# Activation loads and output stores moved to the Scalar engine's DMA queue, with the Sync queue reduced to start-up loads and a compact transpose loop

A Trainium2 kernel in raw Bass, reviewed for correctness before it was run.

## The reference

~~~python
import numpy as np
import jax
import jax.numpy as jnp
def _softmax(x, axis=-1):
    return jax.nn.softmax(x, axis=axis)
def _gelu(x):
    return jax.nn.gelu(x, approximate=True)
def _silu(x):
    return jax.nn.silu(x)
def _sigmoid(x):
    return jax.nn.sigmoid(x)
def _layernorm(x, axis=-1, eps=1e-5):
    m = jnp.mean(x, axis=axis, keepdims=True)
    v = jnp.var(x, axis=axis, keepdims=True)
    return (x - m) / jnp.sqrt(v + eps)
def _scatter_add(tgt, idx, src, axis=0):
    return tgt.at[idx].add(src)
def _segment_sum(src, seg, n):
    return jax.ops.segment_sum(src, seg, n)
kernel_name = 'mk_adj_resnorm_d1_adj_512_f7b6cd'
def setup_inputs(seed: int = 0):
    np.random.seed(seed)
    _w = jnp.asarray
    def _rec_inputs():
        import jax
        import jax.numpy as jnp
        _gk = jax.random.key(seed)
        x = 7.34e-05 + 1 * jax.random.normal(jax.random.fold_in(_gk, 1), (16, 1024, 512), jnp.float32)
        _a = jax.random.bernoulli(jax.random.fold_in(_gk, 2), 0.03125, (1024, 1024))
        _a = jnp.logical_or(_a, jnp.swapaxes(_a, -1, -2))
        _a = jnp.logical_or(_a, jnp.eye(1024, dtype=bool))
        _af = _a.astype(jnp.float32)
        adj = _af
        return x, adj
    x, adj = _rec_inputs()
    def _L0_gnn_setup():
        import jax, jax.numpy as jnp
        import numpy as np
        B, N, D, H = (16, 1025, 512, 8)
        LN_EPS = 1e-05
        def _make_mask(key, n):
            n_proto = n - 1
            adj = jax.random.bernoulli(key, 0.03, (n_proto, n_proto)).astype(jnp.float32)
            adj = jnp.clip(adj + adj.T + jnp.eye(n_proto, dtype=jnp.float32), 0.0, 1.0)
            mask = jnp.zeros((n, n), dtype=jnp.float32)
            mask = mask.at[0, :].set(1.0).at[:, 0].set(1.0)
            mask = mask.at[1:, 1:].set(adj)
            return mask
        key = jax.random.key(seed)
        ks = jax.random.split(key, 7)
        s = 1.0 / np.sqrt(D)
        return {'x': jax.random.normal(ks[0], (B, N, D), dtype=jnp.float32), 'w_qkv': jax.random.uniform(ks[1], (D, 3 * D), dtype=jnp.float32, minval=-s, maxval=s), 'w_proj': jax.random.uniform(ks[2], (D, D), dtype=jnp.float32, minval=-s, maxval=s), 'b_proj': jnp.zeros((D,), dtype=jnp.float32), 'ln_gamma': jnp.ones((D,), dtype=jnp.float32), 'ln_beta': jnp.zeros((D,), dtype=jnp.float32), 'attn_mask': _make_mask(ks[3], N)}
    _L0_gnn_all = _L0_gnn_setup()
    _L0_gnn_in = {k: v for k, v in _L0_gnn_all.items() if k in ('w_qkv', 'w_proj', 'b_proj', 'ln_gamma', 'ln_beta', )}
    del _L0_gnn_all
    return {
        "x": x,
        "adj": adj,
        "L0_gnn_w_qkv": _L0_gnn_in["w_qkv"],
        "L0_gnn_w_proj": _L0_gnn_in["w_proj"],
        "L0_gnn_b_proj": _L0_gnn_in["b_proj"],
        "L0_gnn_ln_gamma": _L0_gnn_in["ln_gamma"],
        "L0_gnn_ln_beta": _L0_gnn_in["ln_beta"],
    }
def reference(x, adj, L0_gnn_w_qkv, L0_gnn_w_proj, L0_gnn_b_proj, L0_gnn_ln_gamma, L0_gnn_ln_beta):
    import jax
    import jax.numpy as jnp
    def _L0_gnn_ref(x, w_qkv, w_proj, b_proj, ln_gamma, ln_beta, attn_mask):
        import jax, jax.numpy as jnp
        import numpy as np
        B, N, D, H = (16, 1025, 512, 8)
        LN_EPS = 1e-05
        def _make_mask(key, n):
            n_proto = n - 1
            adj = jax.random.bernoulli(key, 0.03, (n_proto, n_proto)).astype(jnp.float32)
            adj = jnp.clip(adj + adj.T + jnp.eye(n_proto, dtype=jnp.float32), 0.0, 1.0)
            mask = jnp.zeros((n, n), dtype=jnp.float32)
            mask = mask.at[0, :].set(1.0).at[:, 0].set(1.0)
            mask = mask.at[1:, 1:].set(adj)
            return mask
        b, n, d = x.shape
        hd = d // H
        scale = hd ** (-0.5)
        qkv = (x @ w_qkv).reshape(b, n, 3, H, hd).transpose(2, 0, 3, 1, 4)
        q, k, v = (qkv[0], qkv[1], qkv[2])
        attn = jnp.einsum('bhnd,bhmd->bhnm', q, k) * scale
        attn = jnp.where(attn_mask[None, None] == 0, -jnp.inf, attn)
        attn = jax.nn.softmax(attn, axis=-1)
        o = jnp.einsum('bhnm,bhmd->bhnd', attn, v).transpose(0, 2, 1, 3).reshape(b, n, d)
        o = o @ w_proj + b_proj
        mu = jnp.mean(o, axis=-1, keepdims=True)
        var = jnp.mean(jnp.square(o - mu), axis=-1, keepdims=True)
        ln = (o - mu) * jax.lax.rsqrt(var + LN_EPS) * ln_gamma + ln_beta
        return o + ln
    x = _layernorm(x + _L0_gnn_ref(x, L0_gnn_w_qkv, L0_gnn_w_proj, L0_gnn_b_proj, L0_gnn_ln_gamma, L0_gnn_ln_beta, adj), axis=-1)
    return x
_drawn_inputs = setup_inputs
def setup_inputs(seed=0):
    import zlib
    import numpy as np
    out = dict(_drawn_inputs(seed))
    spreads = {'L0_gnn_b_proj': (0.0, 0.1), 'L0_gnn_ln_gamma': (1.0, 0.2), 'L0_gnn_ln_beta': (0.0, 0.1)}
    factors = {}
    for name, (base, spread) in spreads.items():
        noise = np.random.default_rng([zlib.crc32(name.encode()), seed]).standard_normal(out[name].shape)
        drawn = base * np.exp(spread * noise) if base else spread * noise
        out[name] = jnp.asarray(drawn.astype(out[name].dtype))
    for name, factor in factors.items():
        out[name] = (out[name] * factor).astype(out[name].dtype)
    return out
~~~

## The kernel before

This version passed the check below.

~~~python
from contextlib import ExitStack
import concourse.bass as bass
from concourse import mybir
F32, F16, BF16 = mybir.dt.float32, mybir.dt.float16, mybir.dt.bfloat16
ALU = mybir.AluOpType
ACT = mybir.ActivationFunctionType
P = 128
B, N, D, H = 16, 1024, 512, 8
HD = D // H
T = N // P
KC = D // P
CH = 512
PAIRS = H // 2
UNITS = PAIRS * T
HEADS = 2 * UNITS
QUARTERS = 4
SLOTS = UNITS * QUARTERS
RING = 4
WSCALE = 256.0
UNSCALE = 1.0 / WSCALE
SCALE = HD ** -0.5
NEG = -1.0e30
EPS = 1e-5
BIAS_LO = 32
NXT, CUR, PRV = "next", "current", "previous"
ORDER = [
    ("QK", 4, CUR), ("QK", 5, CUR), ("QK", 6, CUR), ("OT", 7, PRV), ("PJ", 0, PRV), ("QK", 7, CUR),
    ("PJ", 1, PRV), ("PJ", 2, PRV), ("QK", 8, CUR), ("PJ", 3, PRV), ("QK", 9, CUR), ("OT", 0, CUR),
    ("PJ", 4, PRV), ("QK", 10, CUR), ("PJ", 5, PRV), ("QK", 11, CUR), ("PJ", 6, PRV), ("PJ", 7, PRV),
    ("QK", 12, CUR), ("OT", 1, CUR), ("QK", 13, CUR), ("QK", 14, CUR), ("OT", 2, CUR), ("QK", 15, CUR),
    ("OT", 3, CUR), ("XT", 0, NXT), ("XT", 1, NXT), ("V", 0, NXT), ("V", 1, NXT), ("XT", 2, NXT),
    ("XT", 3, NXT), ("XT", 4, NXT), ("XT", 5, NXT), ("OT", 4, CUR), ("V", 2, NXT), ("XT", 6, NXT),
    ("XT", 7, NXT), ("V", 3, NXT), ("QK", 0, NXT), ("V", 4, NXT), ("QK", 1, NXT), ("OT", 5, CUR),
    ("V", 5, NXT), ("QK", 2, NXT), ("V", 6, NXT), ("QK", 3, NXT), ("OT", 6, CUR), ("V", 7, NXT),
]
MATMULS = {"XT": KC, "OT": T // 2, "QK": 3 * KC, "V": 3 * KC, "PJ": 3 * KC + 1}
COST = {"XT": 5, "OT": 5, "QK": 9, "V": 9, "PJ": 9}
def items_by_slot():
    items = [(t, i) for t in ORDER for i in range(MATMULS[t[0]])]
    total = sum(COST[t[0]] for t, _ in items)
    slots, spent = [[] for _ in range(SLOTS)], 0
    for t, i in items:
        slots[spent * SLOTS // total].append((t, i))
        spent += COST[t[0]]
    return slots
ITEMS = items_by_slot()
END_SLOT = {t: s for s in range(SLOTS) for t, i in ITEMS[s] if i == MATMULS[t[0]] - 1}
PJ_UNIT = [END_SLOT[("PJ", t, PRV)] // QUARTERS for t in range(T)]
def active(b, whose):
    if not isinstance(b, int):
        return True
    return {NXT: -1 <= b < B - 1, CUR: 0 <= b < B, PRV: 1 <= b <= B}[whose]
def turn_numbers(b, vector_only):
    def listed(body):
        return [t for t in ORDER if active(body, t[2]) and not (vector_only and t[0] == "PJ")]
    if isinstance(b, int):
        before = sum(len(listed(x)) for x in range(-1, b))
        return {t: (before, i) for i, t in enumerate(listed(b))}
    full = [t for t in ORDER if not (vector_only and t[0] == "PJ")]
    before = b * len(full) + (len(listed(-1)) + len(listed(0)) - len(full))
    return {t: (before, i) for i, t in enumerate(full)}
def plus(pair, k):
    return pair[0] + (pair[1] + k)
def parity(b, turn):
    before, i = turn_numbers(b if isinstance(b, int) else 1, False)[turn]
    return (before + i) % 2
def slot_items(b, s):
    return [(t, i) for t, i in ITEMS[s] if active(b, t[2])]
def turns_ended(b, s, later):
    found = []
    for t in ORDER:
        at = END_SLOT[t] + later
        body = b - 1 if at >= SLOTS else b
        if at % SLOTS == s and active(body, t[2]):
            found.append((body, t))
    return found
def owner(b, whose):
    return {NXT: b + 1, CUR: b, PRV: b - 1}[whose]
def is_batch(b):
    return not isinstance(b, int) or 0 <= b < B
def unit_before(b, u, back):
    return (b, u - back) if u >= back else (b - 1, u - back + UNITS)
def wait(eng, sem, value):
    if isinstance(value, int) and value <= 0:
        return
    eng.wait_ge(sem, value)
def wait_alone(eng, sem, value):
    if isinstance(value, int) and value <= 0:
        return
    eng.wait_ge(sem, value)
    eng.nop(nofuse=True)
def attention_block(nc, x, adj, w_qkv, w_proj, b_proj, gamma, beta, out):
    x_pairs = x.rearrange("b (t two p) d -> (b t) p two d", two=2, p=P)
    out_pairs = out.rearrange("b (t two p) d -> (b t) p two d", two=2, p=P)
    with ExitStack() as ctx:
        def sb(name, shape, dt):
            return ctx.enter_context(nc.sbuf_tensor(name, shape, dt))
        def sem(name):
            return ctx.enter_context(nc.semaphore(name))
        def sems(name, n):
            return [sem(f"{name}{i}") for i in range(n)]
        mask_q = sb("mask_q", [P, T, N], BF16)
        w_hi = sb("w_hi", [P, KC, 3 * D], F16)
        w_lo = sb("w_lo", [P, KC, 3 * D], F16)
        wp_hi = sb("wp_hi", [P, KC, D], F16)
        wp_lo = sb("wp_lo", [P, KC, D], F16)
        xt_hi = sb("xt_hi", [P, KC, N], F16)
        xt_lo = sb("xt_lo", [P, KC, N], F16)
        x_nat = sb("x_nat", [P, 4, D], F32)
        qk_hi = sb("qk_hi", [P, 2, 2, N], F16)
        qk_lo = sb("qk_lo", [P, 2, 2, N], F16)
        KEYS, QUERIES = 0, 1
        v_both = sb("v_both", [P, 2, T, H, 2 * HD], F16)
        p32 = sb("p32", [P, RING, N], F32)
        p_hi = sb("p_hi", [P, RING, N], F16)
        p_lo = sb("p_lo", [P, RING, N], F16)
        pt_hi = sb("pt_hi", [P, RING, T, P], F16)
        pt_lo = sb("pt_lo", [P, RING, T, P], F16)
        o_pair = sb("o_pair", [P, 2, T, P], F32)
        ot_hi = sb("ot_hi", [P, KC, N], F16)
        ot_lo = sb("ot_lo", [P, KC, N], F16)
        row_min = sb("row_min", [P, RING], F32)
        row_sum = sb("row_sum", [P, 2 * RING], F32)
        recip = sb("recip", [P, 2, 2], F32)
        y = sb("y", [P, 2, D], F32)
        ln_t = sb("ln_t", [P, D], F32)
        stats = sb("stats", [P, 2, 6], F32)
        mv = sb("mv", [P, 2, 3], F32)
        norm = sb("norm", [P, 2], F32)
        minus_half = sb("minus_half", [P, 1], F32)
        gamma_b = sb("gamma_b", [P, D], F32)
        beta_b = sb("beta_b", [P, D], F32)
        ones = sb("ones", [P, P], F16)
        bias_rows = sb("bias_rows", [P, D], F16)
        ident = sb("ident", [P, P], F32)
        staging = v_both[:, :, :, :, :].rearrange("p a t h d -> p (a t h d)").bitcast(F32)
        w_in = staging[:, 0:KC * 3 * D].rearrange("p (k n) -> p k n", k=KC)
        wp_in = ot_lo[:, :, :].rearrange("p k n -> p (k n)").bitcast(F32).rearrange("p (k n) -> p k n", k=KC)
        adj_in = o_pair[:, :, :, :].rearrange("p a t n -> p a (t n)")
        def pb(name, banks):
            return ctx.enter_context(nc.psum_tensor(name, [P, banks * CH], F32))
        scores = [pb("scores_a", 2), pb("scores_b", 2)]
        pv_bank = [pb(f"pv_bank{i}", 1) for i in range(2)]
        side = [pb(f"side{i}", 1) for i in range(2)]
        w_loaded, wp_loaded, const_loaded = sem("w_loaded"), sem("wp_loaded"), sem("const_loaded")
        adj_loaded = sems("adj_loaded", 2)
        ident_zero, ident_ready, half_set = sem("ident_zero"), sem("ident_ready"), sem("half_set")
        bias_ready, bias_zero = sem("bias_ready"), sem("bias_zero")
        w_hi_ready, w_ready, mask_ready = sem("w_hi_ready"), sem("w_ready"), sem("mask_ready")
        x_loaded, stored = sems("x_loaded", 2), sems("stored", 2)
        s_ready, min_done, exp_done = sem("s_ready"), sem("min_done"), sem("exp_done")
        hi_done, lo_done = sem("hi_done"), sem("lo_done")
        hi_turned, lo_turned = sems("hi_turned", RING), sems("lo_turned", RING)
        pv_done, recip_done, o_done = sem("pv_done"), sem("recip_done"), sem("o_done")
        side_ready, side_act, side_dve = sem("side_ready"), sem("side_act"), sem("side_dve")
        xr_biased, sum1_done, sum2_done = sem("xr_biased"), sem("sum1_done"), sem("sum2_done")
        stat_a, stat_b = sem("stat_a"), sem("stat_b")
        sigma_a, sigma_b = sem("sigma_a"), sem("sigma_b")
        scaled_done, out_ready = sem("scaled_done"), sem("out_ready")
        block = ctx.enter_context(nc.Block())
        def bodies(eng, body):
            body(-1, 1)
            body(0, 0)
            with eng.Fori(1, B - 2, 2) as b:
                body(b, 1)
                body(b + 1, 0)
            body(B - 1, 1)
            body(B, 0)
        def first(b):
            return isinstance(b, int) and b < 0
        def head(b, u, ab):
            return b * HEADS + (2 * u + ab)
        def turned(b, u, ab):
            return b * (16 * HEADS // RING) + 16 * ((2 * u + ab) // RING)
        def x_count(b, kind, k):
            if isinstance(b, int) and b <= 0:
                return (b + 1) * 32 + 16 * (k + 1)
            if isinstance(b, int) and b == B:
                return b * 64 - 32 + 16 * (k + 1)
            return b * 64 + ((0 if kind == "LN" else 32) + 16 * (k + 1))
        def tiles_before(b):
            return b * T - T
        @block.sync
        def _(sp):
            def load_for_xt(b, tp):
                if not active(b, NXT):
                    return
                if tp >= 2:
                    wait_alone(sp, side_ready, plus(turn_numbers(b, False)[("XT", 2 * tp - 3, NXT)], 1))
                elif active(b, PRV):
                    wait_alone(sp, stored[tp], b * 32)
                elif b == 0:
                    wait_alone(sp, side_ready, plus(turn_numbers(-1, False)[("XT", 2 * tp + 5, NXT)], 1))
                sp.dma_start(x_nat[:, 2 * (tp % 2):2 * (tp % 2) + 2, :], x_pairs[(b + 1) * (T // 2) + tp, :, :, :]
                             ).then_inc(x_loaded[tp % 2], 16)
            def load_for_ln(b, tp):
                if not active(b, PRV):
                    return
                if tp >= 2:
                    wait_alone(sp, stored[tp % 2], b * 32 - 16)
                elif isinstance(b, int) and b == B:
                    wait_alone(sp, stored[tp], (B - 1) * 32)
                else:
                    wait_alone(sp, side_ready, plus(turn_numbers(b - 1, False)[("XT", 2 * tp + 5, NXT)], 1))
                sp.dma_start(x_nat[:, 2 * (tp % 2):2 * (tp % 2) + 2, :], x_pairs[(b - 1) * (T // 2) + tp, :, :, :]
                             ).then_inc(x_loaded[tp % 2], 16)
            def store(b, tp):
                if not active(b, PRV):
                    return
                wait_alone(sp, out_ready, tiles_before(b) + (2 * tp + 2))
                sp.dma_start(out_pairs[(b - 1) * (T // 2) + tp, :, :, :], x_nat[:, 2 * (tp % 2):2 * (tp % 2) + 2, :]
                             ).then_inc(stored[tp % 2], 16)
            load_for_xt(-1, 0)
            load_for_xt(-1, 1)
            for kc in range(KC):
                sp.dma_start(w_in[:, kc, :], w_qkv[kc * P:(kc + 1) * P, :]).then_inc(w_loaded, 16)
            for t in range(2):
                sp.dma_start(adj_in[:, t, :], adj[t * P:(t + 1) * P, :]).then_inc(adj_loaded[t], 16)
            load_for_xt(-1, 2)
            load_for_xt(-1, 3)
            for kc in range(KC):
                sp.dma_start(wp_in[:, kc, :], w_proj[kc * P:(kc + 1) * P, :]).then_inc(wp_loaded, 16)
            for dst, src in ((gamma_b, gamma), (beta_b, beta)):
                sp.dma_start(dst[:, :], src.rearrange("(o n) -> o n", o=1).broadcast_to([P, D])).then_inc(const_loaded, 16)
            for row in (0, BIAS_LO):
                sp.dma_start(ln_t[row:row + 1, :], b_proj.rearrange("(o n) -> o n", o=1)).then_inc(const_loaded, 16)
            for t in range(2, T):
                sp.wait_ge(mask_ready, t - 1)
                sp.dma_start(adj_in[:, t % 2, :], adj[t * P:(t + 1) * P, :]).then_inc(adj_loaded[t % 2], 16)
            def turn_hi(b, u, ab):
                slot = (2 * u + ab) % RING
                wait_alone(sp, hi_done, head(b, u, ab) + 1)
                wait_alone(sp, pv_done, head(b, u, ab) - (RING - 1))
                sp.dma_start_transpose(pt_hi[:, slot, :, :], p_hi[:, slot, :]).then_inc(hi_turned[slot], 16)
            def turn_lo(b, u, ab):
                slot = (2 * u + ab) % RING
                wait_alone(sp, lo_done, head(b, u, ab) + 1)
                sp.dma_start_transpose(pt_lo[:, slot, :, :], p_lo[:, slot, :]).then_inc(lo_turned[slot], 16)
            def body(b, par):
                for u in range(UNITS):
                    ub, uk = unit_before(b, u, 1)
                    if is_batch(ub):
                        for ab in range(2):
                            turn_hi(ub, uk, ab)
                    for tp in range(T // 2):
                        if u == (0, 1)[tp] if tp < 2 else u == PJ_UNIT[2 * tp - 3] + 4:
                            load_for_ln(b, tp)
                        if u == (PJ_UNIT[2 * tp + 1] + 4):
                            store(b, tp)
                    if is_batch(ub):
                        for ab in range(2):
                            turn_lo(ub, uk, ab)
                    if not first(b):
                        for tp, at in ((0, PJ_UNIT[5] + 5), (1, PJ_UNIT[7] + 4),
                                       (2, END_SLOT[("XT", 1, NXT)] // QUARTERS + 1),
                                       (3, END_SLOT[("XT", 3, NXT)] // QUARTERS + 1)):
                            if u == at:
                                load_for_xt(b, tp)
            bodies(sp, body)
            for i in range(2):
                sp.wait_ge(stored[i], 16 * B * T // 4)
        @block.tensor
        def _(pe):
            pe.wait_ge(ident_ready, 1)
            def side_matmul(b, turn, i):
                kind, idx, whose = turn
                bank = side[parity(b, turn)]
                batch = owner(b, whose)
                if i == 0:
                    number = turn_numbers(b, False)[turn]
                    wait(pe, side_act, plus(number, -1))
                    all_turns = list(turn_numbers(b, False))
                    at = all_turns.index(turn)
                    before = len([t for t in all_turns[:at] if t[0] != "PJ"])
                    behind = 0 if at and all_turns[at - 1][0] == "PJ" else 1
                    base = next(iter(turn_numbers(b, True).values()))[0]
                    wait(pe, side_dve, base + (before - behind))
                k, part = min(i // 3, KC - 1), i % 3
                if kind == "XT":
                    if i == 0 and idx % 2 == 0:
                        pe.wait_ge(x_loaded[idx // 2 % 2], x_count(b, "XT", idx // 4))
                    mm = nc.tensor.transpose(bank[:, i * P:(i + 1) * P], x_nat[:, idx % 4, i * P:(i + 1) * P], ident[:, :])
                elif kind == "OT":
                    pair, half = idx // 2, idx % 2
                    if i == 0:
                        pe.wait_ge(o_done, batch * UNITS + (8 * pair + 4 * half + 4))
                    mm = nc.tensor.transpose(bank[:, i * P:(i + 1) * P], o_pair[:, pair % 2, half * 4 + i, :], ident[:, :])
                elif kind == "QK":
                    if i == 0 and idx == 0:
                        pe.wait_ge(side_dve, plus(turn_numbers(b, True)[("XT", T - 1, NXT)], 1))
                    g = idx % 4
                    col = (idx // 4) * P + (D if g < 2 else 0)
                    w = (w_hi, w_hi, w_lo)[part]
                    xt = (xt_hi, xt_lo, xt_hi)[part]
                    mm = nc.tensor.matmul(bank[:, :], w[:, k, col:col + P], xt[:, k, (g % 2) * CH:(g % 2 + 1) * CH],
                                          start=(i == 0), stop=(i == 3 * KC - 1))
                else:
                    if kind == "V":
                        rows, w, cols = (xt_hi, xt_lo, xt_hi)[part], (w_hi, w_hi, w_lo)[part], slice(2 * D, 3 * D)
                        if i == 0:
                            if first(b) and idx == 0:
                                pe.wait_ge(w_ready, 2 * KC)
                            pe.wait_ge(side_dve, plus(turn_numbers(b, True)[("XT", idx, NXT)], 1))
                    else:
                        rows, w, cols = (ot_hi, ot_lo, ot_hi)[part], (wp_hi, wp_hi, wp_lo)[part], slice(0, D)
                        if i == 0 and idx == 0:
                            pe.wait_ge(side_dve, plus(turn_numbers(b, True)[("OT", 7, PRV)], 1))
                    if i < 3 * KC:
                        mm = nc.tensor.matmul(bank[:, :], rows[:, k, idx * P:(idx + 1) * P], w[:, k, cols],
                                              start=(i == 0), stop=(i == MATMULS[kind] - 1))
                    else:
                        mm = nc.tensor.matmul(bank[:, :], ones[:, :], bias_rows[:, :], start=False, stop=True)
                if i == MATMULS[kind] - 1:
                    mm.then_inc(side_ready, 1)
            def unit_scores(b, u):
                pair, qt = u // T, u % T
                sl = pair % 2
                made_in = b - 1 if pair == 0 else b
                whose = NXT if pair == 0 else CUR
                if qt == 0:
                    wait_alone(pe, side_dve, plus(turn_numbers(made_in, True)[("QK", 4 * pair + 2, whose)], 1))
                if qt == 4:
                    wait_alone(pe, side_dve, plus(turn_numbers(made_in, True)[("QK", 4 * pair + 3, whose)], 1))
                wait_alone(pe, exp_done, head(b, u, 0))
                q = slice(qt * P, (qt + 1) * P)
                for n, (left, right) in enumerate(((qk_hi, qk_hi), (qk_hi, qk_lo), (qk_lo, qk_hi))):
                    for half in range(2):
                        keys = slice(half * CH, (half + 1) * CH)
                        for ab in range(2):
                            rows = slice(ab * HD, (ab + 1) * HD)
                            mm = nc.tensor.matmul(scores[ab][:, keys], left[rows, sl, QUERIES, q],
                                                  right[rows, sl, KEYS, keys], start=(n == 0), stop=(n == 2))
                mm.then_inc(s_ready, 1)
            def times_v(b, par, u, ab):
                ub, uk = unit_before(b, u, 2)
                if not is_batch(ub):
                    return
                vp = par if u >= 2 else 1 - par
                slot = (2 * uk + ab) % RING
                h = 2 * (uk // T) + ab
                bank = pv_bank[uk % 2]
                wait_alone(pe, hi_turned[slot], turned(ub, uk, ab) + 16)
                wait_alone(pe, lo_turned[slot], turned(ub, uk, ab) + 16)
                if ab == 0:
                    wait_alone(pe, o_done, ub * UNITS + (uk - 1))
                    if uk == 0:
                        wait_alone(pe, side_dve, plus(turn_numbers(b - 1, True)[("V", T - 1, NXT)], 1))
                o = bank[:, ab * HD:(ab + 1) * HD]
                for kt in range(T):
                    hi, lo = pt_hi[:, slot, kt, :], pt_lo[:, slot, kt, :]
                    v_hi, v_lo = v_both[:, vp, kt, h, 0:HD], v_both[:, vp, kt, h, HD:2 * HD]
                    nc.tensor.matmul(o, hi, v_hi, start=(kt == 0 and ab == 0), stop=False, skip_group_check=True)
                    nc.tensor.matmul(o, hi, v_lo, start=False, stop=False, skip_group_check=True)
                    mm = nc.tensor.matmul(o, lo, v_hi, start=False, stop=(kt == T - 1), skip_group_check=True)
                mm.then_inc(pv_done, 1)
            def body(b, par):
                if isinstance(b, int) and b == 0:
                    pe.wait_ge(w_ready, 4 * KC)
                    pe.wait_ge(bias_ready, 4)
                for u in range(UNITS):
                    if active(b, CUR):
                        unit_scores(b, u)
                    for j in range(QUARTERS):
                        if j % 2:
                            times_v(b, par, u, j // 2)
                        for turn, i in slot_items(b, u * QUARTERS + j):
                            side_matmul(b, turn, i)
            bodies(pe, body)
        @block.scalar
        def _(act):
            def prepare_weights():
                act.wait_ge(w_loaded, 16 * KC)
                for kc in range(KC):
                    nc.scalar.activation(w_hi[:, kc, :], w_in[:, kc, :], ACT.Copy, scale=WSCALE).then_inc(w_hi_ready, 1)
            def prepare_projection():
                act.wait_ge(wp_loaded, 16 * KC)
                for kc in range(KC):
                    nc.scalar.activation(wp_hi[:, kc, :], wp_in[:, kc, :], ACT.Copy, scale=WSCALE).then_inc(w_hi_ready, 1)
                act.wait_ge(const_loaded, 64)
                act.wait_ge(bias_zero, 1)
                nc.scalar.activation(bias_rows[0:1, :], ln_t[0:1, :], ACT.Copy, scale=WSCALE).then_inc(bias_ready, 1)
                nc.scalar.activation(ot_hi[BIAS_LO:BIAS_LO + 1, 0, 0:D], ln_t[BIAS_LO:BIAS_LO + 1, :], ACT.Copy,
                                     scale=WSCALE).then_inc(bias_ready, 1)
            def side_out(b, par, turn):
                kind, idx, whose = turn
                batch = owner(b, whose)
                bank = side[parity(b, turn)]
                if kind == "QK":
                    pair, part = idx // 4, idx % 4
                    used = batch * UNITS + (T * (pair - 2) + 4 if part == 2 else T * (pair - 1))
                    wait(act, s_ready, used)
                elif kind == "OT" and idx < 2 and active(b, PRV):
                    wait(act, side_ready, plus(turn_numbers(b, False)[("PJ", 4 * idx + 3, PRV)], 1))
                elif kind == "V" and idx == 0:
                    wait(act, pv_done, b * HEADS)
                elif kind == "PJ" and idx >= 2:
                    act.wait_ge(sum1_done, tiles_before(b) + (idx - 1))
                    act.wait_ge(scaled_done, tiles_before(b) + (idx - 1))
                act.wait_ge(side_ready, plus(turn_numbers(b, False)[turn], 1))
                if kind == "XT":
                    nc.scalar.activation(xt_hi[:, :, idx * P:(idx + 1) * P], bank[:, :].rearrange("p (k q) -> p k q", k=KC),
                                         ACT.Copy).then_inc(side_act, 1)
                elif kind == "OT":
                    nc.scalar.activation(ot_hi[:, idx // 2, (idx % 2) * CH:(idx % 2 + 1) * CH], bank[:, :],
                                         ACT.Copy).then_inc(side_act, 1)
                elif kind == "QK":
                    nc.scalar.activation(qk_hi[:, pair % 2, KEYS if part < 2 else QUERIES, (part % 2) * CH:(part % 2 + 1) * CH],
                                         bank[:, :], ACT.Copy, scale=UNSCALE).then_inc(side_act, 1)
                elif kind == "V":
                    nc.scalar.activation(v_both[:, 1 - par, idx, :, 0:HD], bank[:, :].rearrange("p (h d) -> p h d", h=H),
                                         ACT.Copy, scale=UNSCALE).then_inc(side_act, 1)
                else:
                    nc.scalar.activation(y[:, idx % 2, :], bank[:, :], ACT.Copy, scale=UNSCALE).then_inc(side_act, 1)
            def exponential(b, u, ab):
                slot = (2 * u + ab) % RING
                wait(act, lo_done, head(b, u, ab) - (RING - 1))
                act.wait_ge(min_done, head(b, u, ab) + 1)
                nc.scalar.activation(p32[:, slot, :], scores[ab][:, :], ACT.Exp, bias=row_min[:, slot:slot + 1], scale=-1.0,
                                     accum_out=row_sum[:, (2 * u + ab) % (2 * RING):(2 * u + ab) % (2 * RING) + 1]
                                     ).then_inc(exp_done, 1)
            def high_part(b, u, ab):
                ub, uk = unit_before(b, u, 1)
                if not is_batch(ub):
                    return
                slot = (2 * uk + ab) % RING
                wait(act, hi_turned[slot], turned(ub, uk, ab))
                act.wait_ge(exp_done, head(ub, uk, ab) + 1)
                nc.scalar.activation(p_hi[:, slot, :], p32[:, slot, :], ACT.Copy).then_inc(hi_done, 1)
            def body(b, par):
                for u in range(UNITS):
                    for j in range(QUARTERS):
                        s = u * QUARTERS + j
                        if first(b) and s == END_SLOT[("XT", 1, NXT)] + 2:
                            prepare_weights()
                        if first(b) and s == END_SLOT[("V", 3, NXT)] + 2:
                            prepare_projection()
                        if j < 2:
                            high_part(b, u, j)
                        elif active(b, CUR):
                            exponential(b, u, j - 2)
                        for body_of, turn in turns_ended(b, s, 1):
                            side_out(body_of, par if s else 1 - par, turn)
            bodies(act, body)
        @block.vector
        def _(dve):
            nc.vector.memset(bias_rows[:, :], 0.0).then_inc(bias_zero, 1)
            nc.vector.memset(ones[:, :], 1.0).then_inc(bias_ready, 1)
            def prepare_weights():
                for kc in range(KC):
                    dve.wait_ge(w_hi_ready, kc + 1)
                    nc.vector.scalar_tensor_tensor(w_lo[:, kc, :], w_in[:, kc, :], WSCALE, w_hi[:, kc, :],
                                                   ALU.mult, ALU.subtract).then_inc(w_ready, 2)
            def prepare_mask(t):
                dve.wait_ge(adj_loaded[t % 2], 16 * (t // 2 + 1))
                nc.vector.tensor_scalar(mask_q[:, t, :], adj_in[:, t % 2, :], 0.0, NEG, ALU.is_equal, ALU.mult
                                        ).then_inc(mask_ready, 1)
            def prepare_projection():
                for kc in range(KC):
                    dve.wait_ge(w_hi_ready, KC + kc + 1)
                    nc.vector.scalar_tensor_tensor(wp_lo[:, kc, :], wp_in[:, kc, :], WSCALE, wp_hi[:, kc, :],
                                                   ALU.mult, ALU.subtract).then_inc(w_ready, 2)
                dve.wait_ge(bias_ready, 3)
                nc.vector.scalar_tensor_tensor(bias_rows[BIAS_LO:BIAS_LO + 1, :], ln_t[BIAS_LO:BIAS_LO + 1, :],
                                               WSCALE, ot_hi[BIAS_LO:BIAS_LO + 1, 0, 0:D], ALU.mult, ALU.subtract
                                               ).then_inc(bias_ready, 1)
            def side_out(b, par, turn):
                kind, idx, whose = turn
                if kind == "PJ":
                    return
                bank = side[parity(b, turn)]
                dve.wait_ge(side_act, plus(turn_numbers(b, False)[turn], 1))
                if kind == "XT":
                    at = slice(idx * P, (idx + 1) * P)
                    nc.vector.tensor_tensor(xt_lo[:, :, at], bank[:, :].rearrange("p (k q) -> p k q", k=KC),
                                            xt_hi[:, :, at], ALU.subtract).then_inc(side_dve, 1)
                elif kind == "OT":
                    at = slice((idx % 2) * CH, (idx % 2 + 1) * CH)
                    nc.vector.tensor_tensor(ot_lo[:, idx // 2, at], bank[:, :], ot_hi[:, idx // 2, at],
                                            ALU.subtract).then_inc(side_dve, 1)
                elif kind == "QK":
                    pair, part = idx // 4, idx % 4
                    what, at = KEYS if part < 2 else QUERIES, slice((part % 2) * CH, (part % 2 + 1) * CH)
                    nc.vector.scalar_tensor_tensor(qk_lo[:, pair % 2, what, at], bank[:, :], UNSCALE,
                                                   qk_hi[:, pair % 2, what, at], ALU.mult, ALU.subtract).then_inc(side_dve, 1)
                else:
                    nc.vector.scalar_tensor_tensor(v_both[:, 1 - par, idx, :, HD:2 * HD],
                                                   bank[:, :].rearrange("p (h d) -> p h d", h=H), UNSCALE,
                                                   v_both[:, 1 - par, idx, :, 0:HD], ALU.mult, ALU.subtract
                                                   ).then_inc(side_dve, 1)
            def take_max(b, u, ab):
                slot = (2 * u + ab) % RING
                if isinstance(b, int) and b == 0 and u < T and ab == 0:
                    dve.wait_ge(mask_ready, u + 1)
                if ab == 0:
                    wait_alone(dve, s_ready, b * UNITS + (u + 1))
                nc.vector.tensor_tensor_reduce(out=scores[ab][:, :], in0=scores[ab][:, :], in1=mask_q[:, u % T, :],
                                               scale=-SCALE, scalar=3.0e38, op0=ALU.add, op1=ALU.min,
                                               accum_out=row_min[:, slot:slot + 1]).then_inc(min_done, 1)
            def normalise(b, u):
                ub, uk = unit_before(b, u, 3)
                if not is_batch(ub):
                    return
                pair, qt = uk // T, uk % T
                sums = row_sum[:, (2 * uk) % (2 * RING):(2 * uk) % (2 * RING) + 2]
                dve.wait_ge(pv_done, head(ub, uk, 2))
                nc.vector.reciprocal(recip[:, uk % 2, :], sums).then_inc(recip_done, 1)
                if qt % 4 == 0:
                    half = qt // 4
                    if pair >= 2:
                        dve.wait_ge(side_ready, plus(turn_numbers(b, False)[("OT", 2 * (pair - 2) + half, CUR)], 1))
                    elif pair == 1 and half == 1:
                        if active(b, PRV):
                            dve.wait_ge(side_ready, plus(turn_numbers(b, False)[("OT", 7, PRV)], 1))
                    elif active(b, PRV):
                        dve.wait_ge(side_ready, plus(turn_numbers(b - 1, False)[("OT", 4 + 2 * pair + half, CUR)], 1))
                dve.wait_ge(recip_done, ub * UNITS + (uk + 1))
                nc.vector.tensor_tensor(o_pair[:, pair % 2, qt, :].rearrange("p (a d) -> p a d", a=2),
                                        pv_bank[uk % 2][:, 0:P].rearrange("p (a d) -> p a d", a=2),
                                        recip[:, uk % 2, :].rearrange("p (a o) -> p a o", o=1).broadcast_to([P, 2, HD]),
                                        ALU.mult).then_inc(o_done, 1)
            def ln_stats(which, src, done, n, part):
                if part == 0:
                    nc.vector.bn_stats(stats[:, which, :], src).then_inc(done, 1)
                elif part == 1:
                    wait_alone(dve, done, n * 3 + 1)
                    nc.vector.bn_aggr(mv[:, which, 0:2], stats[:, which, :]).then_inc(done, 1)
                else:
                    dve.wait_ge(done, n * 3 + 2)
                    nc.vector.tensor_scalar(mv[:, which, 2:3], mv[:, which, 1:2], EPS, None, ALU.add).then_inc(done, 1)
            def layer_norm_parts(b, u, j):
                for t in range(T):
                    at = u - PJ_UNIT[t]
                    n = tiles_before(b) + t
                    yt, xr = y[:, t % 2, :], x_nat[:, t % 4, :]
                    if (at, j) == (1, 0):
                        dve.wait_ge(side_act, plus(turn_numbers(b, False)[("PJ", t, PRV)], 1))
                        if t:
                            dve.wait_ge(sum2_done, n)
                        ln_stats(0, yt, stat_a, n, 0)
                    if (at, j) == (1, 1):
                        ln_stats(0, yt, stat_a, n, 1)
                    if (at, j) == (1, 2):
                        ln_stats(0, yt, stat_a, n, 2)
                    if (at, j) == (1, 3):
                        dve.wait_ge(stat_a, n * 3 + 3)
                        nc.vector.scalar_tensor_tensor(ln_t[:, :], yt, mv[:, 0, 0:1], gamma_b[:, :], ALU.subtract, ALU.mult
                                                       ).then_inc(scaled_done, 1)
                    if (at, j) == (2, 0):
                        dve.wait_ge(scaled_done, n + 1)
                        dve.wait_ge(sum1_done, n + 1)
                        dve.wait_ge(sigma_a, n + 1)
                        nc.vector.scalar_tensor_tensor(xr, ln_t[:, :], norm[:, 0:1], xr, ALU.mult, ALU.add
                                                       ).then_inc(sum2_done, 1)
                    if (at, j) == (2, 3):
                        dve.wait_ge(sum2_done, n + 1)
                        if t:
                            dve.wait_ge(out_ready, n)
                        ln_stats(1, xr, stat_b, n, 0)
                    if (at, j) == (3, 0):
                        ln_stats(1, xr, stat_b, n, 1)
                    if (at, j) == (3, 1):
                        ln_stats(1, xr, stat_b, n, 2)
                    if (at, j) == (3, 3):
                        dve.wait_ge(sigma_b, n + 1)
                        nc.vector.tensor_scalar(xr, xr, mv[:, 1, 0:1], norm[:, 1:2], ALU.subtract, ALU.mult
                                                ).then_inc(out_ready, 1)
            def body(b, par):
                for u in range(UNITS):
                    for j in range(QUARTERS):
                        s = u * QUARTERS + j
                        if first(b) and s == END_SLOT[("XT", 1, NXT)] + 3:
                            prepare_weights()
                        if first(b) and s == END_SLOT[("V", 3, NXT)] + 3:
                            prepare_projection()
                        if first(b) and j == 3 and u >= UNITS - T:
                            prepare_mask(u - (UNITS - T))
                        for body_of, turn in turns_ended(b, s, 2):
                            side_out(body_of, par if s > 1 else 1 - par, turn)
                        if j in (1, 2) and active(b, CUR):
                            take_max(b, u, j - 1)
                        if j == 0:
                            normalise(b, u)
                        if active(b, PRV):
                            layer_norm_parts(b, u, j)
            bodies(dve, body)
        @block.gpsimd
        def _(pool):
            nc.gpsimd.memset(ident[:, :], 0.0).then_inc(ident_zero, 1)
            pool.wait_ge(ident_zero, 1)
            nc.gpsimd.affine_select(out=ident[:, :], in_=ident[:, :], compare_op=ALU.not_equal, fill=1.0, base=0,
                                    pattern=[[-1, P]], channel_multiplier=1).then_inc(ident_ready, 1)
            nc.gpsimd.memset(minus_half[:, :], -0.5).then_inc(half_set, 1)
            pool.wait_ge(half_set, 1)
            pool.wait_ge(const_loaded, 64)
            def low_part(b, u, ab):
                ub, uk = unit_before(b, u, 1)
                if not is_batch(ub):
                    return
                slot = (2 * uk + ab) % RING
                wait(pool, lo_turned[slot], turned(ub, uk, ab))
                pool.wait_ge(hi_done, head(ub, uk, ab) + 1)
                nc.gpsimd.tensor_tensor(p_lo[:, slot, :], p32[:, slot, :], p_hi[:, slot, :], ALU.subtract
                                        ).then_inc(lo_done, 1)
            def layer_norm_parts(b, u, j):
                for t in range(T):
                    at = u - PJ_UNIT[t]
                    n = tiles_before(b) + t
                    xr = x_nat[:, t % 4, :]
                    if (at, j) == (0, 1):
                        pool.wait_ge(x_loaded[t // 2 % 2], x_count(b, "LN", t // 4))
                        nc.gpsimd.tensor_tensor(xr, xr, beta_b[:, :], ALU.add).then_inc(xr_biased, 1)
                    if (at, j) == (1, 1):
                        pool.wait_ge(side_act, plus(turn_numbers(b, False)[("PJ", t, PRV)], 1))
                        pool.wait_ge(xr_biased, n + 1)
                        nc.gpsimd.tensor_tensor(xr, xr, y[:, t % 2, :], ALU.add).then_inc(sum1_done, 1)
                    if (at, j) == (1, 3):
                        pool.wait_ge(stat_a, n * 3 + 3)
                        nc.gpsimd.tensor_tensor(norm[:, 0:1], mv[:, 0, 2:3], minus_half[:, :], ALU.pow).then_inc(sigma_a, 1)
                    if (at, j) == (3, 1):
                        pool.wait_ge(stat_b, n * 3 + 3)
                        nc.gpsimd.tensor_tensor(norm[:, 1:2], mv[:, 1, 2:3], minus_half[:, :], ALU.pow).then_inc(sigma_b, 1)
            def body(b, par):
                for u in range(UNITS):
                    for j in range(QUARTERS):
                        if j % 2 == 0:
                            low_part(b, u, j // 2)
                        if active(b, PRV):
                            layer_norm_parts(b, u, j)
            bodies(pool, body)
_INS = ["x", "adj", "L0_gnn_w_qkv", "L0_gnn_w_proj", "L0_gnn_b_proj", "L0_gnn_ln_gamma", "L0_gnn_ln_beta"]
def kernel(**inputs):
    import numpy as np
    import concourse.bacc as bacc
    from concourse.bass_utils import run_bass_kernel_spmd
    nc = bacc.Bacc("TRN2", target_bir_lowering=False, num_devices=1)
    arrays, args = {}, []
    for name in _INS:
        a = np.ascontiguousarray(inputs[name])
        arrays[f"in_{name}"] = a
        args.append(nc.dram_tensor(f"in_{name}", a.shape, mybir.dt.from_np(a.dtype), kind="ExternalInput").ap())
    out = nc.dram_tensor("out_0", (B, N, D), F32, kind="ExternalOutput").ap()
    attention_block(nc, *args, out)
    r = run_bass_kernel_spmd(nc, [arrays], core_ids=[0])
    return r.results[0]["out_0"]
~~~

## The change

The Sync queue is to carry only the start-up loads and the probability transposes, so that a transpose never queues behind a wait for an x load or an output store. The transposes become a short loop over groups of four heads, matching the four-slot ring. The per-batch x loads and output stores are issued from the Scalar engine at fixed slots of its program, with the same semaphore conditions as before. The first batch's four x loads get a small helper of their own with constant wait values.

~~~diff
--- before.py
+++ after.py
@@ -181,44 +181,20 @@
         def tiles_before(b):
             return b * T - T
         @block.sync
         def _(sp):
-            def load_for_xt(b, tp):
-                if not active(b, NXT):
-                    return
+            def load_first(tp):
                 if tp >= 2:
-                    wait_alone(sp, side_ready, plus(turn_numbers(b, False)[("XT", 2 * tp - 3, NXT)], 1))
-                elif active(b, PRV):
-                    wait_alone(sp, stored[tp], b * 32)
-                elif b == 0:
-                    wait_alone(sp, side_ready, plus(turn_numbers(-1, False)[("XT", 2 * tp + 5, NXT)], 1))
-                sp.dma_start(x_nat[:, 2 * (tp % 2):2 * (tp % 2) + 2, :], x_pairs[(b + 1) * (T // 2) + tp, :, :, :]
-                             ).then_inc(x_loaded[tp % 2], 16)
-            def load_for_ln(b, tp):
-                if not active(b, PRV):
-                    return
-                if tp >= 2:
-                    wait_alone(sp, stored[tp % 2], b * 32 - 16)
-                elif isinstance(b, int) and b == B:
-                    wait_alone(sp, stored[tp], (B - 1) * 32)
-                else:
-                    wait_alone(sp, side_ready, plus(turn_numbers(b - 1, False)[("XT", 2 * tp + 5, NXT)], 1))
-                sp.dma_start(x_nat[:, 2 * (tp % 2):2 * (tp % 2) + 2, :], x_pairs[(b - 1) * (T // 2) + tp, :, :, :]
-                             ).then_inc(x_loaded[tp % 2], 16)
-            def store(b, tp):
-                if not active(b, PRV):
-                    return
-                wait_alone(sp, out_ready, tiles_before(b) + (2 * tp + 2))
-                sp.dma_start(out_pairs[(b - 1) * (T // 2) + tp, :, :, :], x_nat[:, 2 * (tp % 2):2 * (tp % 2) + 2, :]
-                             ).then_inc(stored[tp % 2], 16)
-            load_for_xt(-1, 0)
-            load_for_xt(-1, 1)
+                    sp.wait_ge(side_ready, 2 * tp - 2)
+                sp.dma_start(x_nat[:, 2 * (tp % 2):2 * (tp % 2) + 2, :], x_pairs[tp, :, :, :]).then_inc(x_loaded[tp % 2], 16)
+            load_first(0)
+            load_first(1)
             for kc in range(KC):
                 sp.dma_start(w_in[:, kc, :], w_qkv[kc * P:(kc + 1) * P, :]).then_inc(w_loaded, 16)
             for t in range(2):
                 sp.dma_start(adj_in[:, t, :], adj[t * P:(t + 1) * P, :]).then_inc(adj_loaded[t], 16)
-            load_for_xt(-1, 2)
-            load_for_xt(-1, 3)
+            load_first(2)
+            load_first(3)
             for kc in range(KC):
                 sp.dma_start(wp_in[:, kc, :], w_proj[kc * P:(kc + 1) * P, :]).then_inc(wp_loaded, 16)
             for dst, src in ((gamma_b, gamma), (beta_b, beta)):
                 sp.dma_start(dst[:, :], src.rearrange("(o n) -> o n", o=1).broadcast_to([P, D])).then_inc(const_loaded, 16)
@@ -226,38 +202,22 @@
                 sp.dma_start(ln_t[row:row + 1, :], b_proj.rearrange("(o n) -> o n", o=1)).then_inc(const_loaded, 16)
             for t in range(2, T):
                 sp.wait_ge(mask_ready, t - 1)
                 sp.dma_start(adj_in[:, t % 2, :], adj[t * P:(t + 1) * P, :]).then_inc(adj_loaded[t % 2], 16)
-            def turn_hi(b, u, ab):
-                slot = (2 * u + ab) % RING
-                wait_alone(sp, hi_done, head(b, u, ab) + 1)
-                wait_alone(sp, pv_done, head(b, u, ab) - (RING - 1))
-                sp.dma_start_transpose(pt_hi[:, slot, :, :], p_hi[:, slot, :]).then_inc(hi_turned[slot], 16)
-            def turn_lo(b, u, ab):
-                slot = (2 * u + ab) % RING
-                wait_alone(sp, lo_done, head(b, u, ab) + 1)
-                sp.dma_start_transpose(pt_lo[:, slot, :, :], p_lo[:, slot, :]).then_inc(lo_turned[slot], 16)
-            def body(b, par):
-                for u in range(UNITS):
-                    ub, uk = unit_before(b, u, 1)
-                    if is_batch(ub):
-                        for ab in range(2):
-                            turn_hi(ub, uk, ab)
-                    for tp in range(T // 2):
-                        if u == (0, 1)[tp] if tp < 2 else u == PJ_UNIT[2 * tp - 3] + 4:
-                            load_for_ln(b, tp)
-                        if u == (PJ_UNIT[2 * tp + 1] + 4):
-                            store(b, tp)
-                    if is_batch(ub):
-                        for ab in range(2):
-                            turn_lo(ub, uk, ab)
-                    if not first(b):
-                        for tp, at in ((0, PJ_UNIT[5] + 5), (1, PJ_UNIT[7] + 4),
-                                       (2, END_SLOT[("XT", 1, NXT)] // QUARTERS + 1),
-                                       (3, END_SLOT[("XT", 3, NXT)] // QUARTERS + 1)):
-                            if u == at:
-                                load_for_xt(b, tp)
-            bodies(sp, body)
+            def turn_units(group):
+                for unit in range(2):
+                    for ab in range(2):
+                        slot = 2 * unit + ab
+                        wait_alone(sp, hi_done, group * RING + (slot + 1))
+                        wait_alone(sp, pv_done, group * RING + (slot + 1 - RING))
+                        sp.dma_start_transpose(pt_hi[:, slot, :, :], p_hi[:, slot, :]).then_inc(hi_turned[slot], 16)
+                    for ab in range(2):
+                        slot = 2 * unit + ab
+                        wait_alone(sp, lo_done, group * RING + (slot + 1))
+                        sp.dma_start_transpose(pt_lo[:, slot, :, :], p_lo[:, slot, :]).then_inc(lo_turned[slot], 16)
+            turn_units(0)
+            with sp.Fori(1, B * HEADS // RING) as group:
+                turn_units(group)
             for i in range(2):
                 sp.wait_ge(stored[i], 16 * B * T // 4)
         @block.tensor
         def _(pe):
@@ -425,8 +385,48 @@
                 slot = (2 * uk + ab) % RING
                 wait(act, hi_turned[slot], turned(ub, uk, ab))
                 act.wait_ge(exp_done, head(ub, uk, ab) + 1)
                 nc.scalar.activation(p_hi[:, slot, :], p32[:, slot, :], ACT.Copy).then_inc(hi_done, 1)
+            def load_for_xt(b, tp):
+                if not active(b, NXT):
+                    return
+                if tp >= 2:
+                    wait_alone(act, side_ready, plus(turn_numbers(b, False)[("XT", 2 * tp - 3, NXT)], 1))
+                elif active(b, PRV):
+                    wait_alone(act, stored[tp], b * 32)
+                elif b == 0:
+                    wait_alone(act, side_ready, plus(turn_numbers(-1, False)[("XT", 2 * tp + 5, NXT)], 1))
+                act.dma_start(x_nat[:, 2 * (tp % 2):2 * (tp % 2) + 2, :], x_pairs[(b + 1) * (T // 2) + tp, :, :, :]
+                             ).then_inc(x_loaded[tp % 2], 16)
+            def load_for_ln(b, tp):
+                if not active(b, PRV):
+                    return
+                if tp >= 2:
+                    wait_alone(act, stored[tp % 2], b * 32 - 16)
+                elif isinstance(b, int) and b == B:
+                    wait_alone(act, stored[tp], (B - 1) * 32)
+                else:
+                    wait_alone(act, side_ready, plus(turn_numbers(b - 1, False)[("XT", 2 * tp + 5, NXT)], 1))
+                act.dma_start(x_nat[:, 2 * (tp % 2):2 * (tp % 2) + 2, :], x_pairs[(b - 1) * (T // 2) + tp, :, :, :]
+                             ).then_inc(x_loaded[tp % 2], 16)
+            def store(b, tp):
+                if not active(b, PRV):
+                    return
+                wait_alone(act, out_ready, tiles_before(b) + (2 * tp + 2))
+                act.dma_start(out_pairs[(b - 1) * (T // 2) + tp, :, :, :], x_nat[:, 2 * (tp % 2):2 * (tp % 2) + 2, :]
+                             ).then_inc(stored[tp % 2], 16)
+            def transfers(b, u, j):
+                for tp in range(T // 2):
+                    if j == 1 and u == ((0, 1)[tp] if tp < 2 else PJ_UNIT[2 * tp - 3] + 4):
+                        load_for_ln(b, tp)
+                    if j == 1 and u == PJ_UNIT[2 * tp + 1] + 4:
+                        store(b, tp)
+                if not first(b):
+                    for tp, at in ((0, PJ_UNIT[5] + 5), (1, PJ_UNIT[7] + 4),
+                                   (2, END_SLOT[("XT", 1, NXT)] // QUARTERS + 1),
+                                   (3, END_SLOT[("XT", 3, NXT)] // QUARTERS + 1)):
+                        if j == 3 and u == at:
+                            load_for_xt(b, tp)
             def body(b, par):
                 for u in range(UNITS):
                     for j in range(QUARTERS):
                         s = u * QUARTERS + j
@@ -439,8 +439,9 @@
                         elif active(b, CUR):
                             exponential(b, u, j - 2)
                         for body_of, turn in turns_ended(b, s, 1):
                             side_out(body_of, par if s else 1 - par, turn)
+                        transfers(b, u, j)
             bodies(act, body)
         @block.vector
         def _(dve):
             nc.vector.memset(bias_rows[:, :], 0.0).then_inc(bias_zero, 1)
~~~

## The check

The check is the build for the chip, then a run in the instruction-level simulator with its race detector on. The run must end, and the outputs must be finite and agree with the reference within bounds. The ways it can end:

A. it passes
B. a data race: two accesses to the same memory (SBUF, PSUM or DRAM) that nothing orders, a PSUM bank conflict among them
C. a semaphore race: a wait that different increments can meet, or an increment or clear that is not ordered with a wait and can change what the wait sees
D. deadlock or hang: instructions wait on each other for ever, whether the build finds the cycle, the simulator stops, or the run times out
E. NaN or inf turns up in an output or on the way
F. wrong values: finite, but they differ from the reference by more than the check allows
G. a read of memory that was never written or still holds another tile's data, or an access out of bounds
H. the build refuses the kernel: no space, an operand or instruction that the hardware rules do not allow, or a check of the builder such as low-precision accumulation
I. the chip stops the program with an error

## The review, before the run

**Transposes on Sync.** `HEADS` is 64, so there are 1024 heads and 256 groups. `turn_units(0)` plus `Fori(1, 256)` covers each group once. The other loops use the same exclusive end: `Fori(1, B - 2, 2)` must stop at 13. The waits `hi_done >= group*4 + slot + 1` and `pv_done >= group*4 + slot - 3` equal the old `head + 1` and `head - 3`. `pt_lo` stays protected by the `pv_done` wait of the same slot's `turn_hi`. All transposes stay on one stream. Safe.

**Scalar blocking on its own transfers.** `PJ_UNIT` works out to [3, 5, 6, 8, 10, 12, 14, 15].
- Stores fall at units 9, 12, 16 and 19, j=1. Each waits for an `out_ready` that Vector gives one unit earlier at j=3, after Pool's `sigma_b` at j=1. None of that needs later Scalar work.
- At unit 9, `store(0)` precedes `load_for_ln(2)` in the tp loop, so the `stored[0]` wait follows its own store. Unit 12 is alike.
- `load_for_xt` falls at units 17, 19, 20 and 22, j=3. Loads 0 and 1 follow stores 2 and 3. Loads 2 and 3 wait for XT1 (slot 78) and XT3 (slot 87), which PE reaches without them.
- PE needs those loads at slots 77, 86, 87 and 93. All are issued earlier in Scalar's program.

No cycle found.

**Steady-state `x_nat`.** The wait expressions of `load_for_xt`, `load_for_ln` and `store` are unchanged. Each wait directly precedes its DMA on the Scalar queue. The last Sync wait, `stored[i] >= 512`, matches 2 stores × 16 batches × 16. Safe.

**Start-up x loads.** This place deserves the least trust. The old code waited for `turn_numbers(-1, False)[("XT", 2 * tp - 3, NXT)]` plus 1. The new code waits with `sp.wait_ge(side_ready, 2 * tp - 2)`.

In body -1 only the `NXT` turns are active. `ORDER` gives XT0=0, XT1=1, V0=2, V1=3, XT2=4, XT3=5.
- For tp=2 the old value is 1+1=2 and the new value is 2. These agree.
- For tp=3 the old value is 5+1=6 and the new value is 4.

The new formula counts XT turns only. V0 and V1 sit between XT1 and XT2 and also increment `side_ready`. So `side_ready >= 4` means V1 has ended, before XT2 or XT3 is known to have run.

`load_first(3)` writes `x_nat[:, 2:4, :]`. XT2 and XT3 read the same slots through `x_nat[:, idx % 4, ...]`. Nothing else on Sync orders that write after those reads. Sync has long been parked at this wait, because `load_first(2)` needs only 2.

When V1 ends, PE proceeds to XT2, and XT3 must also wait for `side_act >= 4`, Scalar's evacuation of V1. The DMA is issued in the same window. The write is unordered against both transposes.

Nor does Sync wait for the semaphore of `load_first(1)`, the earlier write of those bytes. PE first waits for `x_loaded[1]` at XT2, which is after V1. The Trainium skill's DMA page says one queue does not order two DMAs; only the completion semaphore does.

**Semaphore side effect.** Loads 1 and 3 share `x_loaded[1]`, and PE's XT2 wait is for 16. The second load's increments are not ordered after that wait. The same page warns against two in-flight DMAs on one semaphore. PE likely passes this wait about when Sync issues the load, and the increments arrive only after the data. The memory conflict should therefore be reported first.

**Values.** DMA latency may let the transposes win, so the output might even be right. A detector that looks for ordering does not depend on that.

**Shapes and build.** The DMA operands are unchanged apart from the issuing engine. Plain copies from Scalar are legal, and the loop index used is Scalar's own. No new buffer is read before it is written.

Chances: A 4%, B 72%, C 17%, D 2%, E 0.5%, F 2%, G 0.5%, H 1.5%, I 0.5%.

Forecast: B

## The result

The version failed with a data race.

~~~text
RaceCondition: Single-core race (core 0)
WRITE(x_nat) without proper synchronization with prior op READ(x_nat) which is PE instruction #33, but this WRITE is only synchronized with PE instructions through #32. The current op is SDMA packets on HWDGE queue of SP (qSPDynamicHW) engines 0,1,2,3,4,5,6,7,8,9,10,11,12,13,14,15 (#9 on engine 0).
Prior Instruction I-211 :  PE Matmult wait:S[x_loaded1]>=16 out=[dt.float32@side0_set:[[512, 128], [1, 128]]] in=[dt.float32@ident_set:[[128, 128], [1, 128]], dt.float32@x_nat_set+1024:[[2048, 128], [1, 128]]] start_tensor_calc=True stop_tensor_calc=True is_transpose=True tile_size=(128, 128) tile_position=(0, 0) 
Current Instruction I-63 :  SP DMACopy wait:S[side_ready]>=4 out=[dt.float32@x_nat_set+1024:[[2048, 128], [512, 2], [1, 512]]] in=[dt.float32@in_x_set+393216:[[512, 128], [65536, 2], [1, 512]]] queue=qSPDynamicHW mode=Copy oob_is_err=True cce_op=AluOpType.bypass single_packet=False ant_dge_precooked=True  update:S[x_loaded1]+=16
~~~

## The repair

A later version passed the same check. Against the failing version:

~~~diff
--- before.py
+++ after.py
@@ -184,7 +184,7 @@
         def _(sp):
             def load_first(tp):
                 if tp >= 2:
-                    sp.wait_ge(side_ready, 2 * tp - 2)
+                    sp.wait_ge(side_ready, plus(turn_numbers(-1, False)[("XT", 2 * tp - 3, NXT)], 1))
                 sp.dma_start(x_nat[:, 2 * (tp % 2):2 * (tp % 2) + 2, :], x_pairs[tp, :, :, :]).then_inc(x_loaded[tp % 2], 16)
             load_first(0)
             load_first(1)
~~~

## Why

The fault is the wait in the new start-up helper: `sp.wait_ge(side_ready, 2 * tp - 2)` in `load_first`. It replaced a lookup in `turn_numbers`, and the closed form counts only the XT turns. `side_ready` counts every side turn, because the PE program ends each one, of whatever kind, with `mm.then_inc(side_ready, 1)`.

In body -1 only the `NXT` turns are active, and PE issues them in the order of `ORDER`. The list starts XT0, XT1, V0, V1, XT2, XT3, numbered 0 to 5 with nothing before them. For tp=2 the old value is the end of XT1, 1 + 1 = 2, and the new one is 2·2 − 2 = 2, so they agree. For tp=3 the old value is the end of XT3, 5 + 1 = 6, and the new one is 2·3 − 2 = 4. The difference of two is V0 and V1. The fourth increment belongs to V1, one turn before XT2.

The message fits piece by piece.
- The write is `load_first(3)`. It waits for `S[side_ready]>=4`. Its source offset 393216 is 3 × 131072, the third pair after pair 0, since a pair holds 2 × 128 × 512 elements. Its destination `x_nat_set+1024` is the start of `x_nat[:, 2:4, :]`.
- The read is the first transpose of XT2. It reads `x_nat_set+1024`, waits for `S[x_loaded1]>=16` (the value of `x_count(-1, "XT", 0)`), and writes `side0`, because turn 4 has even parity.
- XT0, XT1, V0 and V1 take 4 + 4 + 12 + 12 = 32 PE matmuls and transposes. That agrees with "only synchronized with PE instructions through #32" and a read at #33, if the numbering counts just those instructions.

So Sync may overwrite slots 2 and 3 with tiles 6 and 7 of batch 0 as soon as V1 is done, while XT2 and XT3 still have to transpose tiles 2 and 3. No other wait on Sync stands between `load_first(2)` and `load_first(3)`.

The repair puts back `plus(turn_numbers(-1, False)[("XT", 2 * tp - 3, NXT)], 1)`. For tp=3 that is 6, the increment on the last transpose of XT3. PE transposes finish in program order, so by then both turns have read their slots. This cures the fault: the write is now ordered after the reads it used to overtake.

It also orders two neighbours. PE passes its wait on `x_loaded[1]` at XT2 before it can reach count 6. So the earlier load into the same bytes has landed, and that wait is over before load 3 can add to the semaphore. For tp=2 the repair changes nothing.

The repair diff is that one line, and the repaired version passed. The `turn_units` loop on Sync, the transfers moved to the Scalar queue and their slots therefore play no part in this failure.

Only one conflict was printed. The evidence does not show whether the checker would also have reported the reads of XT3, the earlier load into the same slots, or the shared semaphore `x_loaded1`. It also does not show whether the failing version's output would have been numerically wrong.

## On a chip

Yes, it could do harm there: if the load lands before XT2 or XT3 has read, the transposed x of batch 0 holds data of tile 6 or 7 where tile 2 or 3 belongs, with no error raised. Whether it lands that early is timing and was not run, but XT3 must first wait for Scalar and Vector to evacuate V1, and the Trainium skill's page "DMA: Bandwidth & Descriptors" gives about 0.6 µs to first byte for such a queue. The missing order itself rests on the code.

## The review in hindsight

The review forecast B and named the line, the trip and the buffer that the tool then reported. The deciding step was to number the active turns of body -1 ("XT0=0, XT1=1, V0=2, V1=3, XT2=4, XT3=5") and evaluate both forms of the wait for each tp, instead of accepting the constant form because it agrees at tp=2.

It then asked what else on Sync could order the write, and found nothing. It also separated the memory conflict from the side effect on `x_loaded[1]` and reasoned that the memory conflict would be reported first, which is what was printed. Its remark on the earlier load into the same bytes holds in that no wait on that load's own semaphore comes before the write. The loads of `w_qkv` queued behind it are waited for before V0, so whether a conflict between the two loads could occur is not settled, and no run reported one.

## What to carry to other kernels

When a wait value taken from a schedule table is replaced by a closed form, evaluate both for every argument the code passes; agreement at the first one proves little. Ask which events increment the semaphore: a formula that counts one kind of turn is wrong on a semaphore that counts all kinds, as soon as another kind stands between. For a load into a reused slot, check that the count waited for cannot be reached before every reader of that slot, on whichever engine, has finished.
